# A change to a kernel

A Trainium2 kernel in Tile for eight cores. Each change is traced through the code before it is run; then its result is given, and at the end why.

## The inputs

From the reference program:

~~~python
kernel_name = 'mk_decoder_postln_d1_seqx_r4_b71158'
~~~

The reference program's inputs, by name, type and shape, before any split over the cores:

~~~text
x: bfloat16 [16, 256, 512]
ctx_2048: bfloat16 [16, 256, 512]
L0_attn_W_Q: bfloat16 [16, 512, 128]
L0_attn_W_K: bfloat16 [16, 512, 128]
L0_attn_W_V: bfloat16 [16, 512, 128]
L0_attn_W_O: bfloat16 [16, 128, 512]
L0_attn_b_Q: bfloat16 [16, 128]
L0_attn_b_K: bfloat16 [16, 128]
L0_attn_b_V: bfloat16 [16, 128]
L0_attn_b_O: bfloat16 [512]
L0_xattn_Wh: bfloat16 [4, 128, 128]
L0_xattn_wg_w: bfloat16 [512, 512]
L0_xattn_wo_w: bfloat16 [512, 512]
L0_xattn_gn_gamma: bfloat16 [512]
L0_xattn_gn_beta: bfloat16 [512]
L0_ffn_w1: bfloat16 [1408, 512]
L0_ffn_w2: bfloat16 [1408, 512]
L0_ffn_w3: bfloat16 [512, 1408]
~~~

## The kernel

This version passes the check below.

~~~python
import ml_dtypes
import numpy as np
import concourse.bass as bass
import concourse.tile as tile
from concourse import mybir
from concourse.libnrt import PhysicalAddress, get_dma_mask_from_physical, logical_to_physical_core_id
BF = mybir.dt.bfloat16
F32 = mybir.dt.float32
AF = mybir.ActivationFunctionType
OP = mybir.AluOpType
AX = mybir.AxisListType
ALL = [list(range(8))]
RANKS = ("core_a", "core_b", "hbm")
NH = 16
LAG = 3
RS = float(1.0 / np.sqrt(128.0))
def input_shard_spec():
    return {
        "x": (RANKS, None, None),
        "ctx_2048": (RANKS, None, None),
        "L0_ffn_w1": (RANKS, None),
        "L0_ffn_w2": (RANKS, None),
        "L0_ffn_w3": (RANKS, None),
    }
def _routes(arm):
    first = arm.logical - arm.logical % 8
    me = int(arm) % 128
    order = []
    for r in range(8):
        ph = logical_to_physical_core_id(first + r, arm.node_id_4, trn_type="TRN2")
        order.append((bin(get_dma_mask_from_physical(me, ph)).count("1"), r, ph))
    taken, res = 0, {}
    for _, r, ph in sorted(order):
        free = get_dma_mask_from_physical(me, ph) & ~taken
        eng = [e for e in range(16) if free >> e & 1][:2]
        m = sum(1 << e for e in eng)
        taken |= m
        pa = PhysicalAddress.from_phys(ph)
        res[r] = (pa.rid, pa.pnc, m)
    return arm.logical % 8, res
NARM = 256
def _die_routes(arm):
    first, r = arm.logical - arm.logical % 8, arm.logical % 8
    me = int(arm) % 128
    def pick(q, n, taken):
        ph = logical_to_physical_core_id(first + q, arm.node_id_4, trn_type="TRN2")
        free = get_dma_mask_from_physical(me, ph) & ~taken
        m = sum(1 << e for e in [e for e in range(16) if free >> e & 1][:n])
        pa = PhysicalAddress.from_phys(ph)
        return pa.rid, pa.pnc, m
    hop_a, taken = [pick(r ^ 4, 8, 0)], 0
    taken = hop_a[0][2]
    for q in range(4):
        hop_a.append(pick(r - r % 4 + q, 2, taken))
        taken |= hop_a[-1][2]
    hop_b, taken = [], 0
    for q in range(4):
        if q != r % 4:
            hop_b.append(pick(r - r % 4 + q, 4, taken))
            taken |= hop_b[-1][2]
    return r, hop_a, hop_b
I32 = mybir.dt.int32
NEWTON_S = 2.0 ** (-4.0 / 9.0)
NEWTON_K = float(0x5F3759DF) - (4.0 / 9.0) * 2 ** 23
def _route0(arm):
    ph = logical_to_physical_core_id(arm.logical - arm.logical % 8, arm.node_id_4, trn_type="TRN2")
    m = get_dma_mask_from_physical(int(arm) % 128, ph)
    m = sum(1 << e for e in [e for e in range(16) if m >> e & 1][:8])
    pa = PhysicalAddress.from_phys(ph)
    return pa.rid, pa.pnc, m
def _send(tc, cc, items):
    for arm in tc.SwitchCoreId([mybir.EngineType.Pool], n=NARM):
        me, res = _routes(arm)
        for k, src, dst in items:
            cc.remote_dma_fused([
                bass.RemoteDMATransfer(dma_engine_mask=m, pieces=[
                    ([a], [bass.Dst(d, rid=rid, pnc=pnc, write_sem=cc.sems[k].sem)])
                    for a, d in zip(src(r), dst(me), strict=True)])
                for r, (rid, pnc, m) in res.items()])
def _decay():
    gam = (1.0 - 2.0 ** (-5.0 - np.arange(4, dtype=np.float32))).astype(np.float32)
    idx = np.arange(256, dtype=np.float32)
    expo = idx[None, :] - idx[:, None]
    with np.errstate(over="ignore"):
        d = np.where(expo[None] <= 0, gam[:, None, None] ** expo[None], 0.0).astype(np.float32)
    return d / np.sqrt(d.sum(axis=-1, dtype=np.float32))[:, None, :]
def _decay_tables():
    d = _decay() * np.float32(RS)
    dt = d.transpose(0, 2, 1)
    e1 = dt[:, 0:128, 0:128].transpose(1, 0, 2).reshape(128, 8, 64).transpose(1, 0, 2)
    e2 = np.stack([dt[:, 0:128, 128:256], dt[:, 128:256, 128:256]], 0)
    e2 = e2.reshape(8, 128, 128)
    return np.ascontiguousarray(np.concatenate([e1, e2], axis=2), dtype=np.float32)
def _signs():
    pm = np.zeros((128, 114), dtype=ml_dtypes.bfloat16)
    for c0, n in ((0, 64), (64, 48)):
        pm[0:n, c0:c0 + n] = np.eye(n)
        pm[n:2 * n, c0:c0 + n] = -np.eye(n)
        pm[0:2 * n, 112 + (n == 48)] = np.repeat([1.0, -1.0], n)
    return pm
def kernel(tc: tile.TileContext, ins: dict, outs: list) -> None:
    nc = tc.nc
    out = outs[0]
    x, ctx = ins["x"], ins["ctx_2048"]
    WQ, WK, WV, WO = (ins["L0_attn_W_" + c] for c in "QKVO")
    vec, act, pe, pool, sp = nc.vector, nc.scalar, nc.tensor, nc.gpsimd, nc.sync
    q_i, k_i = np.arange(128)[:, None], np.arange(128)[None, :]
    tri = np.where(k_i <= q_i, 0.0, 1e5).astype(np.float32)
    mask_t = nc.inline_tensor(np.concatenate([tri, np.zeros((128, 128), np.float32), tri], 1), name="mask_t")
    id_t = nc.inline_tensor(np.eye(128, dtype=ml_dtypes.bfloat16), name="id_t")
    pm_t = nc.inline_tensor(_signs(), name="pm_t")
    dec_t = nc.inline_tensor(_decay_tables(), name="dec_t")
    with (
        tc.sbuf_pool(name="per", bufs=1) as per,
        tc.sbuf_pool(name="st", bufs=4) as stp,
        tc.psum_pool(name="ps", bufs=1) as ps,
        tc.manual_schedule(engines={mybir.EngineType.PE, mybir.EngineType.SP}),
    ):
        def T(shape, dt, name):
            return per.tile(shape, dt, name=name)
        early_cm = tc.sbuf_pool(name="early", bufs=1)
        early = early_cm.__enter__()
        def E(shape, dt, name):
            return early.tile(shape, dt, name=name)
        def mm_ps(shape=(128, 512), dt=F32):
            return ps.tile(list(shape), dt, name="mm", tag="mm", bufs=2)
        def ch_ps(shape=(128, 512), dt=F32):
            return ps.tile(list(shape), dt, name="ch", tag="ch", bufs=2)
        def sc_ps(shape=(128, 512), dt=F32):
            return ps.tile(list(shape), dt, name="sc", tag="sc", bufs=2)
        def tr_ps(shape):
            return ps.tile(list(shape), BF, name="tr", tag="tr", bufs=1)
        f4n = [0]
        def f4():
            f4n[0] += 1
            return per.tile([128, 2112], BF, name="f4", bufs=4)
        warm = E([128, 512], BF, "warm")
        vec.memset(warm[:], 0.0)
        wp = sc_ps()
        for _ in range(10):
            pe.matmul(wp[:], warm[:, 0:128], warm[:], start=True, stop=True)
        pid = nc.partition_id()
        wq, wkk, wv, bvb = {}, {}, {}, {}
        def ldw(src, h0, n, tag, bufs):
            return early.tile([128, n, 4, 128], BF, name=tag, bufs=bufs), src, h0
        def go(a, lo, hi, eng=sp):
            t, src, h0 = a
            eng.dma_start(out=t[:, lo:hi], in_=src[h0 + lo:h0 + hi].rearrange("h (p k) e -> p h (k e)", k=4))
        xb = T([128, 4, 512], BF, "xb")
        def load_x(s, eng=sp):
            for b in range(2):
                eng.dma_start(out=xb[:, 2 * b + s, :], in_=x[b, s * 128:(s + 1) * 128, :])
        def load_v(ph, g):
            a = ldw(WV, 4 * g, 4, "wv", 3)
            wv[ph, g] = a[0]
            go(a, 0, 4)
            if ph == 0:
                sp.dma_start(out=bvb[:, g * 512:(g + 1) * 512],
                             in_=ins["L0_attn_b_V"][4 * g:4 * g + 4, :].rearrange("h e -> (h e)").unsqueeze(0).to_broadcast([128, 512]))
        bvb = T([128, 2048], BF, "bvb")
        ident = T([128, 128], BF, "ident")
        msk = T([128, 384], F32, "msk")
        def load_heads(ph, h, first=False):
            a, c = ldw(WQ, h, 2, "wq", 3), ldw(WK, h, 2, "wkk", 3)
            wq[ph, h // 2], wkk[ph, h // 2] = a[0], c[0]
            if first:
                go(a, 0, 1, act)
                go(c, 0, 1)
                go(a, 1, 2, act)
                go(c, 1, 2)
            else:
                go(a, 0, 2)
                go(c, 0, 2)
        sp.dma_start(out=xb[:, 0, :], in_=x[0, 0:128, :])
        act.dma_start(out=xb[:, 2, :], in_=x[1, 0:128, :])
        sp.dma_start(out=ident[:], in_=id_t[:, :])
        load_heads(0, 0, True)
        vecs = E([40, 128], BF, "vecs")
        for n, c in enumerate("QK"):
            pool.dma_start(out=vecs[n * 16:(n + 1) * 16, :], in_=ins["L0_attn_b_" + c][:, :])
        pool.dma_start(out=vecs[32:36, :], in_=ins["L0_xattn_gn_gamma"][:].rearrange("(h e) -> h e", h=4))
        pool.dma_start(out=vecs[36:40, :], in_=ins["L0_xattn_gn_beta"][:].rearrange("(h e) -> h e", h=4))
        sp.dma_start(out=msk[:], in_=mask_t[:, :])
        load_v(0, 0)
        load_heads(0, 2)
        load_heads(0, 4)
        load_v(0, 1)
        wo = T([128, NH, 512], BF, "wo")
        w1s, w3t = f4(), f4()
        w1a = w1s[:, 0:1024].rearrange("p (n d) -> p n d", n=2)
        w1b = w1s[0:96, 1024:2048].rearrange("p (n d) -> p n d", n=2)
        w3s = w3t[:, 0:1408]
        pm = E([128, 114], BF, "pm")
        mine8 = E([128, 3, 704], BF, "mine8")
        mine = [mine8[:, n, :] for n in range(3)]
        def load_ffn():
            for n, nm in enumerate(("L0_ffn_w1", "L0_ffn_w2")):
                sp.dma_start(out=w1a[:, n, :], in_=ins[nm][0:128, :])
                for k in range(2):
                    sp.dma_start(out=w1b[48 * k:48 * k + 48, n, :], in_=ins[nm][128:176, :])
            for k in range(2):
                sp.dma_start(out=w3s[64 * k:64 * k + 64, :], in_=ins["L0_ffn_w3"][:, :])
            sp.dma_start(out=pm[:], in_=pm_t[:, :])
        cb = {}
        whx = E([128, 4, 128], BF, "whx")
        bo = T([128, 512], BF, "bo")
        wg = T([128, 4, 512], BF, "wg")
        wox = T([128, 4, 512], BF, "wox")
        dec = T([128, 192], F32, "dec")
        def load_ctx(k):
            if k == 0:
                sp.dma_start(out=whx[:], in_=ins["L0_xattn_Wh"].rearrange("h d e -> d h e"))
            cb[k] = early.tile([128, 512], BF, name="cb", bufs=4)
            b, t = divmod(k, 2)
            sp.dma_start(out=cb[k][:], in_=ctx[b, t * 128:(t + 1) * 128, :])
        def load_wo(k):
            h = k * 4
            sp.dma_start(out=wo[:, h:h + 4, :], in_=WO[h:h + 4].rearrange("h e d -> e h d"))
        def load_rest():
            sp.dma_start(out=bo[:], in_=ins["L0_attn_b_O"][:].unsqueeze(0).to_broadcast([128, 512]))
            sp.dma_start(out=dec[:], in_=dec_t[bass.ds(pid, 1)].rearrange("o p f -> (o p) f"))
        def load_gate():
            sp.dma_start(out=wg[:], in_=ins["L0_xattn_wg_w"].rearrange("(h p) d -> p h d", p=128))
            sp.dma_start(out=wox[:], in_=ins["L0_xattn_wo_w"].rearrange("(h p) d -> p h d", p=128))
        nident = E([128, 128], BF, "nident")
        vec.tensor_scalar(nident[:], ident[:], -1.0, None, OP.mult)
        ones = T([128, 128], BF, "ones")
        vec.memset(ones[:], 1.0)
        onesf = T([128, 128], F32, "onesf")
        vec.memset(onesf[:], 1.0)
        xT = early.tile([128, 4, 2, 2, 128], BF, name="xT")
        def x_trans(s, bs=(0, 1)):
            for b in bs:
                tp = ch_ps((128, 4, 128), BF)
                for dk in range(4):
                    pe.transpose(tp[:, dk, :], xb[:, 2 * b + s, dk::4], ident[:])
                if s == 0 and b == 1:
                    act.copy(xT[:, :, s, b, :], tp[:])
                else:
                    vec.tensor_copy(xT[:, :, s, b, :], tp[:])
        x_trans(0)
        tp = tr_ps((128, 40))
        pe.transpose(tp[:], vecs[:], ident[0:40, 0:40])
        vT = T([128, 40], F32, "vT")
        vec.tensor_copy(vT[:], tp[:])
        nbq = T([128, 16], F32, "nbq")
        vec.tensor_scalar(nbq[:], vT[:, 0:16], -RS, None, OP.mult)
        qT, kT, vS, zT = {}, {}, {}, {}
        def qk_proj(s, h):
            qT[s, h] = per.tile([128, 2, 128], BF, name="qT", bufs=3)
            kT[s, h] = per.tile([128, 2, 128], BF, name="kT%d" % s, bufs=3 if s else NH)
            p = mm_ps((128, 2, 256))
            for n, w in enumerate((wq, wkk)):
                for dk in range(4):
                    pe.matmul(p[:, n, :], w[s, h // 2][:, h % 2, dk, :], xT[:, dk, s, :, :], start=dk == 0, stop=dk == 3)
            for n, (t, bias, scale) in enumerate(((qT[s, h], nbq[:, h:h + 1], -RS), (kT[s, h], vT[:, 16 + h:17 + h], 1.0))):
                d = t[:].rearrange("p b q -> p (b q)")
                if h % 2 == 0 or (s == 1 and 8 < h < 15):
                    act.activation(d, p[:, n, :], AF.Identity, bias=bias, scale=scale)
                else:
                    vec.tensor_scalar(d, p[:, n, :], scale, bias, OP.mult, OP.add)
        def v_proj(s, g, r):
            hi, b = divmod(r, 2)
            if r == 0:
                vS[s, g] = per.tile([128, 2, 512], BF, name="vS%d" % s, bufs=2 if s else 4)
            cs = slice(256 * hi, 256 * hi + 256)
            p = mm_ps((128, 256))
            for dk in range(4):
                pe.matmul(p[:], xT[:, dk, s, b, :], wv[s, g][:, 2 * hi:2 * hi + 2, dk, :], start=dk == 0, stop=dk == 3)
            vec.tensor_tensor(vS[s, g][:, b, cs], p[:], bvb[:, g * 512 + 256 * hi:g * 512 + 256 * hi + 256], OP.add)
        live = {}
        def attn_scores(s, h):
            w = 128 * (s + 1)
            lo = 128 * s
            sc = sc_ps((128, 2, 256))
            sm = stp.tile([128, 2], F32, name="sm")
            nm = stp.tile([128, 2], F32, name="nm")
            rs = stp.tile([128, 2], F32, name="rs")
            ms = per.tile([128, 2, 256], F32, name="ms", bufs=2)
            e = per.tile([128, 2, 256], BF, name="e", bufs=4)
            for b in range(2):
                for c in range(s + 1):
                    pe.matmul(sc[:, b, c * 128:(c + 1) * 128], qT[s, h][:, b, :], kT[c, h][:, b, :], start=True, stop=True)
            for b in range(2):
                vec.tensor_tensor_reduce(ms[:, b, 0:w], sc[:, b, 0:w], msk[:, lo:lo + w], 1.0, 3.0e38,
                                         OP.add, OP.min, nm[:, b:b + 1])
                act.activation(e[:, b, 0:w], ms[:, b, 0:w], AF.Exp, bias=nm[:, b:b + 1], scale=-1.0,
                               accum_out=sm[:, b:b + 1])
            vec.reciprocal(rs[:], sm[:])
            for b in range(2):
                vec.tensor_scalar(e[:, b, 0:w], e[:, b, 0:w], rs[:, b:b + 1], None, OP.mult)
            live[s, h] = e
        last = [None]
        def attn_t(s, h):
            e = live.pop((s, h))
            n = s + 1
            tp = tr_ps((128, 2, 2, 128))
            for b in range(2):
                for c in range(n):
                    pe.transpose(tp[:, c, b, :], e[:, b, c * 128:(c + 1) * 128], ident[:])
            eT = per.tile([128, 2, 2, 128], BF, name="eT", bufs=2)
            last[0] = vec.tensor_copy(eT[:, 0:n], tp[:, 0:n]).ins
            live[s, h] = eT
        lz = [None]
        def attn_z(s, h):
            eT = live.pop((s, h))
            n = s + 1
            z = ps.tile([128, 2, 128], F32, name="z", tag="z", bufs=1)
            hs = slice((h % 4) * 128, (h % 4 + 1) * 128)
            for b in range(2):
                for c in range(n):
                    pe.matmul(z[:, b, :], vS[c, h // 4][:, b, hs], eT[:, c, b, :], start=c == 0, stop=c == s)
            if h == 0:
                zT[s] = per.tile([128, NH, 2, 128], BF, name="zT", bufs=1)
            lz[0] = act.copy(zT[s][:, h], z[:]).ins
        gs = E([128, 8], F32, "gs")
        w1f, w2f = T([128, 4, 1408], BF, "w1f"), T([128, 4, 1408], BF, "w2f")
        w3q = T([128, 8, 11, 64], BF, "w3q")
        gall = E([128, 8, 8], F32, "gall")
        def gamma_abs(i):
            if i == 0:
                pool.memset(gs[:], 0.0)
            if i == 0 or i == 1:
                todo = ((128, w1a[:, i, :], i),)
            elif i == 2 or i == 3:
                todo = ((48, w1b[0:48, i - 2, :], 3 + i - 2),)
            else:
                k = i - 4
                todo = ((64, w3s[0:64, 512 * k:min(1408, 512 * k + 512)], (2, 5, 6)[k]),)
            for np_, w, col in todo:
                t = early.tile([128, 512], BF, name="qa", bufs=2)
                with tc.issue_after(lz[0]):
                    act.activation(t[0:np_, 0:w.shape[-1]], w, AF.Abs, accum_out=gs[0:np_, col:col + 1])
        def gamma_exchange():
            with tc.collective(replica_groups=ALL, shared_outs=[gall[:]], sems=1) as cc:
                inc = cc.remote_dma_broadcast_einops(gall[:], gs[:], remote_sem=cc.sems[0], repeat="R p f -> S p R f")
                cc.wait_inc(cc.sems[0], inc, acquire=[gall[:]])
        thr, nthr = E([128, 3], F32, "thr"), E([128, 3], F32, "nthr")
        qneg = {}
        qneg = {}
        sgn = E([128, 2], F32, "sgn")
        def qt_ps(dst, w, t):
            pe.matmul(dst, w, ident[:], start=True, stop=False)
            pe.matmul(dst, t, nident[:], start=False, stop=True)
        def quantize(k):
            if k == 0:
                p = tr_ps((128, 128)).bitcast(F32) if False else mm_ps((128, 64))
                pe.matmul(p[:], onesf[:], gall[:].rearrange("p r c -> p (r c)"), start=True, stop=True)
                tot = E([128, 8], F32, "tot")
                vec.tensor_reduce(tot[:], p[:].rearrange("p (r c) -> p c r", r=8), AX.X, OP.add)
                vec.tensor_tensor(thr[:, 2:3], tot[:, 2:3], tot[:, 5:6], OP.add)
                vec.tensor_tensor(thr[:, 2:3], thr[:, 2:3], tot[:, 6:7], OP.add)
                vec.tensor_tensor(thr[:, 0:2], tot[:, 0:2], tot[:, 3:5], OP.add)
                vec.tensor_scalar(thr[:], thr[:], 0.5 / (1408.0 * 512.0), 0.5e-8, OP.mult, OP.add)
                vec.tensor_scalar(nthr[:], thr[:], -1.0, None, OP.mult)
                vec.tensor_copy(sgn[:], pm[:, 112:114])
            elif k <= 2:
                n = k - 1
                t = early.tile([128, 512], BF, name="qn%d" % n, bufs=1)
                pool.tensor_scalar(t[:], w1a[:, n, :], nthr[:, n:n + 1], None, OP.is_lt)
                pool.tensor_scalar(w1a[:, n, :], w1a[:, n, :], thr[:, n:n + 1], None, OP.is_gt)
                pool.tensor_scalar(w1b[:, n, :], w1b[:, n, :], sgn[0:96, 1:2], thr[0:96, n:n + 1], OP.mult, OP.is_gt)
                qneg[n] = t
            elif k == 3:
                pool.tensor_scalar(w3s, w3s, sgn[:, 0:1], thr[:, 2:3], OP.mult, OP.is_gt)
            elif k <= 7:
                n, d0 = (k - 4) // 2, 2 * (k % 2)
                m3 = mine[n].rearrange("p (k c) -> p k c", k=4)
                tp = ch_ps((128, 2, 176))
                for dk in range(2):
                    ds = slice((d0 + dk) * 128, (d0 + dk + 1) * 128)
                    qt_ps(tp[:, dk, 0:128], w1a[:, n, ds], qneg[n][:, ds])
                    pe.matmul(tp[:, dk, 128:176], w1b[:, n, ds], pm[0:96, 64:112], start=True, stop=True)
                act.copy(m3[:, d0:d0 + 2, :], tp[:])
            elif k <= 9:
                lo, hi = (0, 6) if k == 8 else (6, 11)
                tp = ch_ps((128, 6, 64))
                for j in range(lo, hi):
                    pe.matmul(tp[:, j - lo, :], w3s[:, j * 128:(j + 1) * 128], pm[:, 0:64], start=True, stop=True)
                act.copy(mine[2].rearrange("p (j c) -> p j c", j=11)[:, lo:hi, :], tp[:, 0:hi - lo, :])
        qc = {}
        def quant_pieces(n, m):
            w = (w1f, w2f, w3q)[n]
            if n == 2:
                return [w[:, m].rearrange("p j c -> p (j c)")]
            return [w[:, dk, m * 176:(m + 1) * 176] for dk in range(4)]
        def quant_mine(n):
            return [mine[n]] if n == 2 else [mine[n][:, dk * 176:(dk + 1) * 176] for dk in range(4)]
        def quant_hop(h):
            if h == 0:
                qc["cm"] = tc.collective(replica_groups=ALL, shared_outs=[w1f[:], w2f[:], w3q[:]], sems=6)
                qc["cc"] = qc["cm"].__enter__()
            cc = qc["cc"]
            for arm in tc.SwitchCoreId([mybir.EngineType.Pool], n=NARM):
                me, hop_a, hop_b = _die_routes(arm)
                for n in range(3):
                    src = quant_mine(n) if h == 0 else quant_pieces(n, me ^ 4)
                    dst = quant_pieces(n, me if h == 0 else me ^ 4)
                    cc.remote_dma_fused([
                        bass.RemoteDMATransfer(dma_engine_mask=m, pieces=[
                            ([a], [bass.Dst(d, rid=rid, pnc=pnc, write_sem=cc.sems[3 * h + n].sem)])
                            for a, d in zip(src, dst, strict=True)])
                        for rid, pnc, m in (hop_b if h else hop_a)])
            for n, t in enumerate((w1f, w2f, w3q)):
                cc.wait_inc(cc.sems[3 * h + n], 12 if h else 16, acquire=[t[:]])
            if h == 1:
                qc["cm"].__exit__(None, None, None)
        cT = E([128, 4, 512], BF, "cT")
        gT = T([128, 4, 512], BF, "gT")
        vx = T([128, 2, 2, 4, 128], BF, "vx")
        whT = E([128, 4, 128], BF, "whT")
        mw = E([128, 4, 128], BF, "mw")
        def ctx_side(i):
            if i == -1:
                tp = ch_ps((128, 4, 128), BF)
                for h in range(4):
                    pe.transpose(tp[:, h, :], whx[:, h, :], ident[:])
                vec.tensor_copy(whT[:], tp[:])
            if i == 0:
                p = ch_ps((128, 4, 128))
                for h in range(4):
                    pe.matmul(p[:, h, :], whT[:, h, :], whT[:, h, :], start=True, stop=True)
                vec.tensor_copy(mw[:], p[:])
            if 1 <= i < 5:
                tt = i - 1
                tp = ch_ps((128, 4, 128), BF)
                for h in range(4):
                    pe.transpose(tp[:, h, :], cb[tt][:, h * 128:(h + 1) * 128], ident[:])
                vec.tensor_copy(cT[:, :, tt * 128:(tt + 1) * 128], tp[:])
            if 5 <= i < 9:
                h = i - 5
                p = ch_ps()
                pe.matmul(p[:], mw[:, h, :], cT[:, h, :], start=True, stop=True)
                act.copy(gT[:, h, :], p[:])
            if 9 <= i < 13:
                tt = i - 9
                p = ch_ps((128, 4, 128))
                for h in range(4):
                    pe.matmul(p[:, h, :], cT[:, h, tt * 128:(tt + 1) * 128], whx[:, h, :], start=True, stop=True)
                act.copy(vx[:, tt // 2, tt % 2], p[:])
        mhalf = T([128, 2], F32, "mhalf")
        vec.memset(mhalf[:], -0.5)
        def rstd_of(mv, eps, n, on_pool=False):
            if on_pool:
                ve = stp.tile([128, n], F32, name="ve")
                vec.tensor_scalar(ve[:], mv[:, :, 1], eps, None, OP.add)
                r = stp.tile([128, n], F32, name="rstd")
                pool.tensor_tensor(r[:], ve[:], mhalf[:, 0:n], OP.pow)
                return r
            ve = stp.tile([128, n], F32, name="ve")
            vec.tensor_scalar(ve[:], mv[:, :, 1], eps, None, OP.add)
            r = stp.tile([128, n], F32, name="rstd")
            vec.tensor_scalar(r[:].bitcast(I32), ve[:].bitcast(I32), -0.5, NEWTON_K, OP.mult, OP.add)
            sc = NEWTON_S
            for _ in range(2):
                t = stp.tile([128, n], F32, name="nt")
                if n == 1:
                    vec.scalar_tensor_tensor(t[:], r[:], ve[:], r[:], OP.mult, OP.mult)
                else:
                    vec.tensor_tensor(t[:], r[:], r[:], OP.mult)
                    vec.tensor_tensor(t[:], t[:], ve[:], OP.mult)
                vec.scalar_tensor_tensor(r[:], t[:], -3.0 * sc * sc, r[:], OP.add, OP.mult)
                sc = -2.0 * sc ** 3
            return r
        def ln_stats(mv, k, src):
            st6 = stp.tile([128, 6], F32, name="st6")
            vec.bn_stats(st6[:], src)
            vec.bn_aggr(mv[:, k, :], st6[:])
        def ln_apply(dst, src, mv, rstd, k, on_act):
            if on_act:
                nb = stp.tile([128, 1], F32, name="nb")
                vec.scalar_tensor_tensor(nb[:], mv[:, k, 0:1], -1.0, rstd[:, k:k + 1], OP.mult, OP.mult)
                act.activation(dst, src, AF.Identity, bias=nb[:], scale=rstd[:, k:k + 1])
            else:
                vec.tensor_scalar(dst, src, mv[:, k, 0:1], rstd[:, k:k + 1], OP.subtract, OP.mult)
        def layernorm(dst, src, eps=1e-5, on_act=False, on_pool=False):
            mv = stp.tile([128, 1, 2], F32, name="mv")
            ln_stats(mv, 0, src)
            ln_apply(dst, src, mv, rstd_of(mv, eps, 1, on_pool), 0, on_act)
        x1 = f4()[:, 0:2048].rearrange("p (s b d) -> p s b d", s=2, b=2)
        x1T = f4()[:, 0:2048].rearrange("p (k s b d) -> p k s b d", k=4, s=2, b=2)
        wT = f4()[:, 0:2048].rearrange("p (k s d) -> p k s d", k=4, s=2)
        x2 = T([128, 2, 2, 512], BF, "x2")
        x2T = x1T
        wTb = T([128, 4, 2, 256], BF, "wTb")
        id2 = T([128, 128], BF, "id2")
        vec.tensor_scalar(id2[:], ident[:], 2.0, None, OP.mult)
        fin = x1
        xr = xb
        def fold_bo():
            for k in (0, 2, 1, 3):
                pool.tensor_tensor(xr[:, k, :], xb[:, k, :], bo[:], OP.add)
        def transp(dst, src, on_act=True):
            tp = ch_ps((128, 4, 128), BF)
            for h in range(4):
                pe.transpose(tp[:, h, :], src[:, h * 128:(h + 1) * 128], ident[:])
            if on_act:
                act.copy(dst, tp[:])
            else:
                vec.tensor_copy(dst, tp[:])
        op = {}
        def oproj(s, b, lo=0, hi=NH):
            if lo == 0:
                op[s, b] = mm_ps() if s else ch_ps()
                pe.matmul(op[s, b][:], ident[:], xr[:, 2 * b + s, :], start=True, stop=False)
            p = op[s, b]
            for h in range(lo, hi):
                pe.matmul(p[:], zT[s][:, h, b, :], wo[:, h, :], start=False, stop=h == NH - 1)
            if hi == NH and s == 0:
                with tc.high_priority():
                    layernorm(x1[:, s, b, :], p[:])
            elif hi == NH and b == 1:
                with tc.high_priority():
                    mv = stp.tile([128, 2, 2], F32, name="mv2")
                    for k in range(2):
                        ln_stats(mv, k, op[1, k][:])
                    rstd = rstd_of(mv, 1e-5, 2, True)
                    for k in (1, 0):
                        ln_apply(x1[:, 1, k, :], op[1, k][:], mv, rstd, k, k == 1)
        def x1_trans(s, b):
            transp(x1T[:, :, s, b, :], x1[:, s, b, :], on_act=b == 0)
        ex, aS, oS = {}, {}, {}
        def s_partial(s):
            nb = 1 + s
            w = 512 * nb
            sp_b = per.tile([128, 8, 128], BF, name="spb", bufs=1)
            rcv = per.tile([128, 8, 128], BF, name="rcv", bufs=1)
            flat = sp_b[:].rearrange("p r f -> p (r f)")
            for tb in range(nb):
                p = ch_ps((128, 4, 128))
                for h in range(4):
                    for b in range(2):
                        pe.matmul(p[:, h, :], gT[:, h, b * 256 + tb * 128:b * 256 + (tb + 1) * 128],
                                  x1T[:, h, s, b, :], start=b == 0, stop=b == 1)
                cp = act.copy if tb == s else vec.tensor_copy
                cp(flat[:, tb * 512:(tb + 1) * 512], p[:].rearrange("p h s -> p (h s)"))
            f = w // 8
            ex[s] = flat, rcv
        def s_send(s):
            f = 64 * (1 + s)
            flat, rcv = ex[s]
            rf = rcv[:].rearrange("p r f -> p (r f)")
            with tc.collective(replica_groups=ALL, shared_outs=[rcv[:]], sems=1) as cc:
                _send(tc, cc, [(0, lambda r: [flat[:, r * f:(r + 1) * f]], lambda m: [rf[:, m * f:(m + 1) * f]])])
                cc.wait_inc(cc.sems[0], 16, acquire=[rcv[:]])
        def s_reduce(s):
            f = 64 * (1 + s)
            rcv = ex[s][1][:].rearrange("p r f -> p (r f)")
            am = per.tile([128, 128], BF, name="am", bufs=1)
            aa = per.tile([128, 1024], BF, name="aa", bufs=1)
            sm = per.tile([128, 128], F32, name="ssum", bufs=1)
            p = ch_ps((128, 128))
            for r in range(8):
                pe.matmul(p[:, 0:f], ident[:], rcv[:, r * f:(r + 1) * f], start=r == 0, stop=r == 7)
            d = dec[:, 0:64] if s == 0 else dec[:, 64:192]
            vec.tensor_tensor(sm[:, 0:f], p[:, 0:f], d, OP.mult)
            sa = per.tile([128, 128], F32, name="sabs", bufs=1)
            vec.tensor_scalar(sa[:, 0:f], sm[:, 0:f], 1.0, None, OP.max)
            vec.scalar_tensor_tensor(am[:, 0:f], sm[:, 0:f], -1.0, sa[:, 0:f], OP.mult, OP.max)
            ex[s] = am, aa
        def s_gather(s):
            f = 64 * (1 + s)
            am, aa = ex[s]
            with tc.collective(replica_groups=ALL, shared_outs=[aa[:]], sems=1) as cc:
                _send(tc, cc, [(0, lambda r: [am[:, 0:f]], lambda m: [aa[:, m * f:(m + 1) * f]])])
                cc.wait_inc(cc.sems[0], 16, acquire=[aa[:]])
            aS[s] = aa[:]
        def w_gate(s, db):
            p = mm_ps((128, 2, 256)) if s else ch_ps((128, 2, 256))
            for d2 in range(2):
                for h in range(4):
                    pe.matmul(p[:, d2, :], wg[:, h, (db + d2) * 128:(db + d2 + 1) * 128],
                              x1T[:, h, s, :, :], start=h == 0, stop=h == 3)
            act.activation(wT[:, db:db + 2, s, :], p[:], AF.Relu)
            for h in range(db, db + 2):
                act.activation(wTb[:, h, s, :], wT[:, h, s, :], AF.Identity, scale=vT[:, 36 + h:37 + h])
                vec.tensor_scalar(wT[:, h, s, :], wT[:, h, s, :], vT[:, 32 + h:33 + h], None, OP.mult)
        def x_o(s):
            oh = [ch_ps((128, 2, 2, 128)) if s == 0 else sc_ps((128, 2, 2, 128)) for _ in range(2)]
            for h in range(4):
                for tb in range(2):
                    if s == 0:
                        lh = aS[0][:, h * 128:(h + 1) * 128] if tb == 0 else ones[:]
                    else:
                        lh = aS[1][:, tb * 512 + h * 128:tb * 512 + (h + 1) * 128]
                    pe.matmul(oh[h // 2][:, h % 2], lh, vx[:, :, tb, h, :], start=tb == 0, stop=tb == 1)
            oS[s] = oh
        yns, mvs = {}, {}
        def x_norm(s):
            oh = oS[s]
            mv = stp.tile([128, 2, 2], F32, name="mv2")
            for b in range(2):
                st12 = stp.tile([128, 2, 6], F32, name="st12")
                for hp in range(2):
                    vec.bn_stats(st12[:, hp, :], oh[hp][:, :, b, :])
                vec.bn_aggr(mv[:, b, :], st12[:].rearrange("p a b -> p (a b)"))
            rstd = rstd_of(mv, 1e-3, 2, s == 1)
            nb = stp.tile([128, 2], F32, name="nb2")
            vec.scalar_tensor_tensor(nb[:], mv[:, :, 0], -1.0, rstd[:], OP.mult, OP.mult)
            for b in range(2):
                yn = yns[s, b] = per.tile([128, 4, 128], BF, name="yn", bufs=2)
                vec.tensor_scalar(yn[:, 0:2, :], oh[0][:, :, b, :], mv[:, b, 0:1], rstd[:, b:b + 1], OP.subtract, OP.mult)
                act.activation(yn[:, 2:4, :], oh[1][:, :, b, :], AF.Identity, bias=nb[:, b:b + 1], scale=rstd[:, b:b + 1])
        gp = {}
        def x_gate(s, bs0=(0, 1)):
            if bs0[0] == 0:
                gp[s] = per.tile([128, 4, 2, 128], BF, name="pT", bufs=1)
            pT = gp[s]
            for b in bs0:
                yT = ch_ps((128, 4, 128), BF)
                for h in range(4):
                    pe.transpose(yT[:, h, :], yns[s, b][:, h, :], ident[:])
                yg = per.tile([128, 4, 128], BF, name="yg", bufs=2)
                bs = slice(b * 128, (b + 1) * 128)
                vec.tensor_tensor(yg[:], yT[:], wT[:, :, s, bs], OP.mult)
                vec.tensor_tensor(pT[:, :, b, :], yg[:], wTb[:, :, s, bs], OP.add)
        xo = {}
        def x_out(s, bs0=(0, 1)):
            pT = gp[s]
            if bs0[0] == 0:
                xo[s] = stp.tile([128, 2, 2], F32, name="mv2")
            mv = xo[s]
            pp = {}
            for b in bs0:
                p = pp[b] = ch_ps()
                pe.matmul(p[:], ident[:], x1[:, s, b, :], start=True, stop=False)
                for h in range(4):
                    pe.matmul(p[:], pT[:, h, b, :], wox[:, h, :], start=False, stop=h == 3)
                if s:
                    layernorm(x2[:, s, b, :], p[:], on_act=b == 1, on_pool=True)
                else:
                    ln_stats(mv, b, p[:])
            if s == 0:
                rstd = rstd_of(mv, 1e-5, 2)
                for b in (1, 0):
                    ln_apply(x2[:, s, b, :], pp[b][:], mv, rstd, b, b == 1)
        def x2_trans(s, bs0=(0, 1)):
            for b in bs0:
                transp(x2T[:, :, s, b, :], x2[:, s, b, :], on_act=b == 0 or s == 0)
        def wsl(w, dk, j):
            return w[:, dk, j * 128:(j + 1) * 128]
        hT, th = {}, []
        def hid(dst, p0, p1, shape):
            t = late.tile(shape, F32, name="th", bufs=3)
            tt = t[:] if len(shape) == 2 else t[:, 0:p0.shape[1]]
            act.activation(tt, p0, AF.Tanh, scale=0.5)
            last[0] = vec.scalar_tensor_tensor(dst, tt, 1.0, p1, OP.add, OP.mult).ins
        def ffn_a(j0, j1):
            for j in range(j0, j1):
                if j % 2 == 0:
                    hT[0, j // 2] = late.tile([128, 2, 256], BF, name="hA", bufs=6)
                p = (sc_ps((128, 2, 256)) if j < 2 else mm_ps((128, 2, 256)) if j > 3 else
                     ps.tile([128, 2, 256], F32, name=("tr", "z")[j - 2], tag=("tr", "z")[j - 2], bufs=1))
                for n, w in enumerate((w1f, w2f)):
                    for dk in range(4):
                        pe.matmul(p[:, n, :], wsl(w, dk, j), x2T[:, dk, 0, :, :], start=dk == 0, stop=dk == 3)
                hid(hT[0, j // 2][:, j % 2, :], p[:, 0, :], p[:, 1, :], [128, 256])
        def ffn_b(b, lo=0, hi=11):
            for j0 in range(lo, hi, 2):
                nj = min(2, 11 - j0)
                if j0 % 4 == 0:
                    hT[1 + b, j0 // 4] = late.tile([128, 4, 128], BF, name="hB", bufs=6)
                p = (mm_ps, sc_ps, ch_ps)[(1, 1, 2, 2, 0, 0)[j0 // 2] if b == 0 else j0 // 2 % 2 * 2]((128, 2, 2, 128))
                for jj in range(nj):
                    for n, w in enumerate((w1f, w2f)):
                        for dk in range(4):
                            pe.matmul(p[:, n, jj, :], wsl(w, dk, j0 + jj), x2T[:, dk, 1, b, :], start=dk == 0, stop=dk == 3)
                hid(hT[1 + b, j0 // 4][:, j0 % 4:j0 % 4 + nj, :], p[:, 0, 0:nj], p[:, 1, 0:nj], [128, 2, 128])
        fo = {}
        def ffn_out(s, b, lo=0, hi=11):
            if lo == 0:
                fo[s, b] = sc_ps() if s else mm_ps()
            p = fo[s, b]
            for j in range(lo, hi):
                lh = hT[0, j // 2][:, j % 2, b * 128:(b + 1) * 128] if s == 0 else hT[1 + b, j // 4][:, j % 4, :]
                pe.matmul(p[:], lh, w3q[:, :, j, :], start=j == 0, stop=j == 10)
            if hi == 11 and s == 1:
                ln3(s, b)
        def ln3(s, b):
            r3 = late.tile([128, 512], F32, name="r3", bufs=1)
            vec.scalar_tensor_tensor(r3[:], x2[:, s, b, :], 2.0, fo[s, b][:], OP.mult, OP.add)
            layernorm(fin[:, s, b, :], r3[:], 4e-5)
        def ffn_last():
            st = stp.tile([128, 2, 6], F32, name="st12")
            mv = stp.tile([128, 1, 2], F32, name="mv")
            pp = []
            for k in range(2):
                cs = slice(256 * k, 256 * k + 256)
                p = sc_ps((128, 256)) if k == 0 else ch_ps((128, 256))
                pe.matmul(p[:], id2[:], x2[:, 1, 1, cs], start=True, stop=False)
                for j in range(11):
                    pe.matmul(p[:], hT[2, j // 4][:, j % 4, :], w3q[:, 4 * k:4 * k + 4, j, :], start=False, stop=j == 10)
                vec.bn_stats(st[:, k, :], p[:])
                pp.append(p)
            vec.bn_aggr(mv[:, 0, :], st[:].rearrange("p a b -> p (a b)"))
            rstd = rstd_of(mv, 4e-5, 1, True)
            for k in (1, 0):
                ln_apply(fin[:, 1, 1, 256 * k:256 * k + 256], pp[k][:], mv, rstd, 0, k == 1)
        def sem_of(k, me):
            return k + (k == 3) * ((me > 3) + (me > 5))
        def emit(cc, pieces):
            for arm in tc.SwitchCoreId([mybir.EngineType.Pool], n=NARM):
                me, res = _routes(arm)
                rid, pnc, m = _route0(arm)
                for s, b in pieces:
                    k = 2 * s + b
                    d = ev[k][:, me, :]
                    nh = 2 if k == 3 else 1
                    w = 512 // nh
                    if me:
                        for i in range(nh):
                            cs = slice(i * w, i * w + w)
                            cc.remote_dma_fused([bass.RemoteDMATransfer(
                                dma_engine_mask=m, srcs=[fin[:, s, b, cs]],
                                dsts=[bass.Dst(d[:, cs], rid=rid, pnc=pnc, write_sem=cc.sems[sem_of(k, me)].sem)])])
                    elif k == 3:
                        cc.wait_entry_barrier(synchronizes=[fin[:, s, b, :]])
                        cc.wait_inc(cc.sems[3], 3 * 16, acquire=[ev[k][:, 1:4, :]])
                        cc.wait_inc(cc.sems[4], 2 * 16, acquire=[ev[k][:, 4:6, :]])
                        cc.wait_inc(cc.sems[5], 2 * 16, acquire=[ev[k][:, 6:8, :]])
                    else:
                        cc.wait_entry_barrier(synchronizes=[fin[:, s, b, :]])
                        cc.wait_inc(cc.sems[k], 7 * 8, acquire=[ev[k][:, 1:8, :]])
        def store(pieces):
            ov = out.rearrange("(r b) s d -> s r b d", b=2)
            with tc.If(pid == 0):
                for s, b in pieces:
                    k = 2 * s + b
                    sl = slice(s * 128, (s + 1) * 128)
                    sp.dma_start(out=ov[sl, 0, b, :], in_=fin[:, s, b, :])
                    if k == 3:
                        sp.dma_start(out=ov[sl, 4:6, b, :], in_=ev[k][:, 4:6, :])
                        sp.dma_start(out=ov[sl, 1:4, b, :], in_=ev[k][:, 1:4, :])
                        sp.dma_start(out=ov[sl, 6:8, b, :], in_=ev[k][:, 6:8, :])
                    else:
                        sp.dma_start(out=ov[sl, 1:8, b, :], in_=ev[k][:, 1:8, :])
        def hp(f, *a):
            with tc.high_priority():
                return f(*a)
        def step(g):
            if 0 <= g - LAG < 2 * NH:
                attn_t(*divmod(g - LAG, NH))
            if g < 2 * NH:
                qk_proj(*divmod(g, NH))
            if 0 <= g - 1 < 2 * NH:
                attn_scores(*divmod(g - 1, NH))
            q, r = divmod(g - 1, 4)
            if 0 <= q < 8:
                v_proj(q // 4, q % 4, r)
            for f, *a in mid.get(g, ()):
                f(*a)
            if 0 <= g - LAG < 2 * NH:
                attn_z(*divmod(g - LAG, NH))
            if g % 2 == 0 and g // 2 + 3 < NH:
                k = g // 2 + 3
                load_heads(k // 8, 2 * (k % 8))
            if g % 4 == 2 and g // 4 + 2 < 8:
                k = g // 4 + 2
                load_v(k // 4, k % 4)
        def drain(g):
            attn_t(*divmod(g - LAG, NH))
            if g == 32:
                attn_scores(1, NH - 1)
                v_proj(1, 3, 3)
                oproj(1, 0, 0, 13)
            if g == 33:
                oproj(1, 1, 0, 13)
            if g == 34:
                for b in range(2):
                    oproj(1, b, 13, 15)
            attn_z(*divmod(g - LAG, NH))
        loads = {0: load_ffn, 3: lambda: load_ctx(0), 5: lambda: load_ctx(1), 6: lambda: load_x(1), 7: lambda: (load_ctx(2), load_ctx(3)),
                 8: lambda: load_wo(0),
                 9: lambda: load_wo(1), 11: lambda: load_wo(2), 12: lambda: load_wo(3), 10: load_rest,
                 16: load_gate}
        mid = {
            10: [(ctx_side, 9)], 11: [(ctx_side, 10)], 12: [(ctx_side, 11)], 13: [(ctx_side, 12)],
            14: [(ctx_side, 5)], 15: [(ctx_side, 6)], 16: [(ctx_side, 7)], 17: [(ctx_side, 8)],
            18: [(quantize, 4)], 19: [(quantize, 5)], 20: [(quantize, 6)], 21: [(x1_trans, 0, 1)],
            22: [(hp, s_partial, 0), (s_send, 0)], 23: [(w_gate, 0, 0)], 25: [(w_gate, 0, 2)],
        }
        plan = {
            5: [(gamma_abs, 0)], 6: [(gamma_abs, 1)], 7: [(gamma_abs, 2), (ctx_side, -1)], 8: [(gamma_abs, 3), (ctx_side, 0)],
            9: [(gamma_abs, 4), (ctx_side, 1)], 10: [(gamma_abs, 5), (ctx_side, 2)],
            11: [(gamma_abs, 6), (gamma_exchange,), (ctx_side, 3)], 12: [(ctx_side, 4)],
            13: [(x_trans, 1, (0,))], 14: [(x_trans, 1, (1,)), (fold_bo,)],
            15: [(quantize, 0), (quantize, 1), (quantize, 2), (quantize, 3)],
            18: [(oproj, 0, 0)], 19: [(oproj, 0, 1)], 20: [(x1_trans, 0, 0)], 21: [(quantize, 7)],
            22: [(quantize, 8)], 23: [(quantize, 9)], 24: [(hp, s_reduce, 0), (s_gather, 0)],
            25: [(quant_hop, 0)], 26: [(x_o, 0), (x_norm, 0)],
            28: [(quant_hop, 1)], 29: [(x_gate, 0, (0,))], 30: [(x_gate, 0, (1,))], 31: [(x_out, 0)],
        }
        for g in range(2 * NH):
            step(g)
            if g in loads:
                loads[g]()
            for f, *a in plan.get(g, ()):
                f(*a)
        early_cm.__exit__(None, None, None)
        late_cm = tc.sbuf_pool(name="late", bufs=1, reuse_waits="tile")
        late = late_cm.__enter__()
        for g in range(2 * NH, 2 * NH + LAG):
            drain(g)
        hp(x2_trans, 0)
        oproj(1, 0, 15)
        oproj(1, 1, 15)
        ffn_a(0, 3)
        hp(x1_trans, 1, 1)
        hp(x1_trans, 1, 0)
        ffn_a(3, 4)
        hp(s_partial, 1)
        s_send(1)
        w_gate(1, 0)
        w_gate(1, 2)
        ffn_a(4, 6)
        hp(s_reduce, 1)
        s_gather(1)
        ffn_a(6, 10)
        hp(x_o, 1)
        hp(x_norm, 1)
        ffn_a(10, 11)
        ffn_out(0, 0)
        hp(x_gate, 1, (0,))
        hp(x_gate, 1, (1,))
        ffn_out(0, 1, 0, 3)
        hp(x_out, 1, (0,))
        hp(x_out, 1, (1,))
        ffn_out(0, 1, 3, 9)
        hp(x2_trans, 1, (0,))
        ffn_out(0, 1, 9)
        ev = {}
        for k in range(4):
            ev[k] = late.tile([128, 8, 512], BF, name="ev%d" % k)[:]
        with tc.collective(replica_groups=ALL, shared_outs=[ev[k] for k in range(4)], sems=6) as cc:
            ffn_b(0, 0, 2)
            hp(x2_trans, 1, (1,))
            ln3(0, 0)
            ln3(0, 1)
            ffn_b(0, 2)
            emit(cc, [(0, 0), (0, 1)])
            ffn_out(1, 0)
            ffn_b(1)
            emit(cc, [(1, 0)])
            ffn_last()
            emit(cc, [(1, 1)])
        store([(0, 0), (0, 1), (1, 0), (1, 1)])
        late_cm.__exit__(None, None, None)
~~~

## The check

Each version is built for the chip and then run in the instruction-level simulator with its race detector on. The run must end, and the outputs must be finite and agree with the reference within bounds. A version can fail by a data race, a semaphore race, a deadlock, NaN or inf, wrong values, a read of memory that it has not written, or a refusal by the build. The simulator fills memory that was never written with NaN and refuses most reads of bytes that still belong to an earlier tile. Tile gives a tile its slot at its first write; tiles of one tag take their slots in the order in which the code first writes them, while other ready work may be reordered; a deadlock over slots is found when the kernel is built. The race detector takes semaphore waits and drains, with what follows from them, as order. Queue order serves between TensorE's matmuls and transposes, except in the row-tile case below; on another engine it does not order a compute instruction's write after an earlier compute instruction's read, whatever the distance. It also counts as data races, when nothing orders them, two engines on one PSUM bank and 32-partition quadrant, reads included; two matmuls from different row tiles of one tiling mode into one bank and quadrant; and two Pool instructions in which different Q7 cores both read or both write the same 16 partitions, the cores being counted from each operand's start partition. A wait on an engine's compute instruction covers its earlier compute instructions. Most reads of SBUF or PSUM bytes last written under another tensor's name are refused, padding included.

## Change 1, to the kernel above

~~~diff
--- before.py
+++ after.py
@@ -776,8 +776,8 @@
         mid = {
             10: [(ctx_side, 9)], 11: [(ctx_side, 10)], 12: [(ctx_side, 11)], 13: [(ctx_side, 12)],
             14: [(ctx_side, 5)], 15: [(ctx_side, 6)], 16: [(ctx_side, 7)], 17: [(ctx_side, 8)],
-            18: [(quantize, 4)], 19: [(quantize, 5)], 20: [(quantize, 6)], 21: [(x1_trans, 0, 1)],
-            22: [(hp, s_partial, 0), (s_send, 0)], 23: [(w_gate, 0, 0)], 25: [(w_gate, 0, 2)],
+            19: [(oproj, 0, 1)], 20: [(quantize, 5)], 21: [(x1_trans, 0, 1)],
+            22: [(hp, s_partial, 0), (s_send, 0)], 23: [(w_gate, 0, 0)], 24: [(quantize, 9)], 25: [(w_gate, 0, 2)],
         }
         plan = {
             5: [(gamma_abs, 0)], 6: [(gamma_abs, 1)], 7: [(gamma_abs, 2), (ctx_side, -1)], 8: [(gamma_abs, 3), (ctx_side, 0)],
@@ -785,8 +785,8 @@
             11: [(gamma_abs, 6), (gamma_exchange,), (ctx_side, 3)], 12: [(ctx_side, 4)],
             13: [(x_trans, 1, (0,))], 14: [(x_trans, 1, (1,)), (fold_bo,)],
             15: [(quantize, 0), (quantize, 1), (quantize, 2), (quantize, 3)],
-            18: [(oproj, 0, 0)], 19: [(oproj, 0, 1)], 20: [(x1_trans, 0, 0)], 21: [(quantize, 7)],
-            22: [(quantize, 8)], 23: [(quantize, 9)], 24: [(hp, s_reduce, 0), (s_gather, 0)],
+            18: [(oproj, 0, 0)], 19: [(quantize, 4)], 20: [(x1_trans, 0, 0)], 21: [(quantize, 6)],
+            22: [(quantize, 7)], 23: [(quantize, 8)], 24: [(hp, s_reduce, 0), (s_gather, 0)],
             25: [(quant_hop, 0)], 26: [(x_o, 0), (x_norm, 0)],
             28: [(quant_hop, 1)], 29: [(x_gate, 0, (0,))], 30: [(x_gate, 0, (1,))], 31: [(x_out, 0)],
         }
~~~

### Trace

1. The diff, hunk by hunk.
   - Hunk 1, `mid`: `quantize 4` leaves 18. `quantize 5` moves 19 to 20, replacing `quantize 6`. `(oproj, 0, 1)` enters at 19 and `(quantize, 9)` at 24. Touched: PSUM tag `ch` (2 slots), `zT`, `xr`, `wo`, `x1`, `w1a`, `w1b`, `qneg`, `w3s`, `mine`.
   - Hunk 2, `plan`: `quantize 4` lands at 19, 6 at 21, 7 at 22, 8 at 23; `oproj(0,1)` leaves 19 and `quantize 9` leaves 23. Touched: `ch`, `w1a`, `w1b`, `qneg`, `w3s`, `mine`. No shape, semaphore count or operand changes.

2. Is every call still made once? The new positions are q4 plan 19, q5 mid 20, q6 plan 21, q7 plan 22, q8 plan 23, q9 mid 24; `oproj(0,0)` is plan 18 and `oproj(0,1)` mid 19. None is lost or doubled, and q0 to q3 stay at plan 15.

3. Does `oproj(0,1)` read a finished `zT[0]`? `mid` runs before `attn_z` of the same step. At g=19, `attn_z` handles divmod(16,16) = (1,0). Head (0,15) ran at g=18, where `act.copy(zT[s][:, h], z[:])` was issued. All sixteen heads are therefore written earlier in the code, and Tile makes the matmul wait for the copy. `xr` comes from `fold_bo` at 14, and the last quarter of `wo` from `load_wo(3)` at 12.

4. `zT` has `bufs=1`, and `zT[1]` is first written by `attn_z(1,0)` at 19. Could that overwrite `zT[0]` or block? The readers of `zT[0]` are the two `oproj(0,·)` calls, and both now precede that z matmul in PE's manual order. The copy into `zT[1]` waits for PE work already ahead. Previously the second reader came after the z matmul, so the slot hand-over is now simpler.

5. `ch` order on PE, by hand:
   - 18: oproj00.
   - 19: oproj01, q4.
   - 20: q5, x1T(0,0).
   - 21: x1T(0,1), q6.
   - 22: s_partial, q7.
   - 23: w_gate(0,0), q8.
   - 24: q9, s_reduce.
   - 25: w_gate(0,2).
   - 26: two for x_o.

   With two slots, each tile needs the release of one of the tiles that hold them; if they are released in order, q4 needs the layernorm of oproj00; q5 that of oproj01; x1T(0,0) the q4 copy. Does a release depend on a later PE instruction? The layernorms need only their own `p`; the quantize copies need only their own matmuls and `mine`. x1T(0,0) reads x1 from oproj00, already past. No such cycle appears here.

6. Is there a hidden slot dependency? `f4` has `bufs=4` but five tiles: `w1s`, `w3t`, `x1`, `x1T`, `wT`. `wT` is first written by `w_gate(0,0)` at mid 23, through `act.activation(wT[:, db:db+2, s, :], ...)`, and takes a slot given up by an earlier tile. `w1s` is read by q4 to q7 through `w1a` and `w1b`. q7 is now at plan 22, one place before mid 23. Its matmuls precede the gate matmuls on PE, so `w1s` can be released in time. `w3t` is still read by q8 and q9 afterwards, but q7's end frees the `w1s` slot. Had q7 gone past 23, `w_gate`'s activation would wait for it while `ch` filled; it has not.

7. Do gate writes damage late quantize reads? The fifth tile waits for every accessor of `w1s`, Pool's threshold writes and q7's PE reads included. q8 and q9 read `w3s`, whose own tile remains live.

8. q9 at mid 24 and `quant_hop(0)` at plan 25: `quant_mine(2)` sends `mine[2]`, columns 0 to 5 from q8 and 6 to 10 from q9, both earlier. `mine[0]` and `mine[1]` are filled by q4/q5 and q6/q7: `d0 = 2*(k%2)` gives dk 0 and 2. The sends follow the copies by Tile's dependency. The `early` pool closes after the loop.

9. q9 precedes it on PE, so its slot does not depend on that data. The remote data needs `s_partial` at 22 on every core, which needs x1T only. No circle among the cores.

10. PSUM accumulation: each moved call issues its whole group inside one `ch` tile, and the Trainium skill's PSUM page says a `first_mm` clears bits only in its own bank and written quadrants. In q4 to q7 each `qt_ps` pair finishes before the next start, so no open partial sum is cleared. `oproj(0,1)` has its own bank, apart from the `z` tag.

11. Forecast: no data race, unwritten read or slot cycle was found. The riskiest access is `wT` taking `w1s`'s slot, closed by `22: [(quantize, 7)]` standing before `23: [(w_gate, 0, 0)]`; next is `zT`, closed by `oproj(0,1)` preceding `attn_z(1,0)`. The version should pass.

Verdict before the run: it passes the check (chance of passing: 93 in 100).

### Result

The version passed the check.

## Why change 1 passed

A near version read memory that it had not written, or went out of bounds:

~~~text
concourse.bass_interp.WorkerFailure: Worker process crashed during simulation: 1 (exit code 1), 2 (exit code 1), 3 (exit code 1), 4 (exit code 1), 5 (exit code 1), 6 (exit code 1), 7 (exit code 1), 8 (exit code 1)
Worker 1 raised RuntimeError: Attempt to read data for sbuf tensor zT_362 (id: 86) accessed memory that's uninitialized
(The other workers' errors are in this exception's `raised`, and on stderr.)
~~~

From that version to this one:

~~~diff
--- before.py
+++ after.py
@@ -777,6 +777,6 @@
             10: [(ctx_side, 9)], 11: [(ctx_side, 10)], 12: [(ctx_side, 11)], 13: [(ctx_side, 12)],
             14: [(ctx_side, 5)], 15: [(ctx_side, 6)], 16: [(ctx_side, 7)], 17: [(ctx_side, 8)],
-            18: [(oproj, 0, 0)], 19: [(oproj, 0, 1)], 20: [(quantize, 6)], 21: [(x1_trans, 0, 1)],
-            22: [(hp, s_partial, 0), (s_send, 0)], 23: [(w_gate, 0, 0)], 25: [(w_gate, 0, 2)],
+            19: [(oproj, 0, 1)], 20: [(quantize, 5)], 21: [(x1_trans, 0, 1)],
+            22: [(hp, s_partial, 0), (s_send, 0)], 23: [(w_gate, 0, 0)], 24: [(quantize, 9)], 25: [(w_gate, 0, 2)],
         }
         plan = {
@@ -786,6 +786,6 @@
             13: [(x_trans, 1, (0,))], 14: [(x_trans, 1, (1,)), (fold_bo,)],
             15: [(quantize, 0), (quantize, 1), (quantize, 2), (quantize, 3)],
-            18: [(quantize, 4)], 19: [(quantize, 5)], 20: [(x1_trans, 0, 0)], 21: [(quantize, 7)],
-            22: [(quantize, 8)], 23: [(quantize, 9)], 24: [(hp, s_reduce, 0), (s_gather, 0)],
+            18: [(oproj, 0, 0)], 19: [(quantize, 4)], 20: [(x1_trans, 0, 0)], 21: [(quantize, 6)],
+            22: [(quantize, 7)], 23: [(quantize, 8)], 24: [(hp, s_reduce, 0), (s_gather, 0)],
             25: [(quant_hop, 0)], 26: [(x_o, 0), (x_norm, 0)],
             28: [(quant_hop, 1)], 29: [(x_gate, 0, (0,))], 30: [(x_gate, 0, (1,))], 31: [(x_out, 0)],
~~~

The change could most easily break the order between `oproj(0, ·)` and the last head of `zT[0]`. In `step`, the `mid` calls run before `attn_z`, and `plan` runs after the whole step.

`attn_z(0,15)` runs at g = 15 + `LAG` = 18, and `oproj` reads `zT[s][:, h, b, :]` for all of `range(lo, hi)`, 0 to 15. So 18 is too early for `oproj` in `mid`, but right in `plan`. Here `18: [(oproj, 0, 0)]` stands in `plan`, and `19: [(oproj, 0, 1)]` in `mid` comes a step after head 15's `act.copy` was issued.

The near version put `18: [(oproj, 0, 0)]` in `mid`. Its message names `zT_362` as uninitialized. It does not name the reader, but the code leaves one: only `oproj` reads `zT`, and at `mid` 18 the `oproj(0,0)` matmul of head 15 reads the one head not yet written. `oproj(0,1)` stands at `mid` 19 in both versions, and the other lines that differ move only `quantize` calls, which do not touch `zT`.

The deciding rule comes from the code's call order together with the check's refusal of unwritten reads: Tile makes a read wait for writes already traced, not for a later one. Keeping `oproj(0,1)` at `mid` 19 is also safe for the single `zT` slot, because both readers precede `attn_z(1,0)`.

On a chip. No chip run of this version is shown, and a pass in the simulator leaves that open.

The trace in hindsight. The forecast was right. Step 3 decided it: it placed head (0,15) at g=18 and `mid` before `attn_z`, so `oproj(0,1)` at 19 reads written heads. It applied this in words only to `oproj(0,1)`; that `oproj(0,0)` follows through `plan` 18 is left implicit.

Step 9 is false in "needs x1T only": `s_partial` also multiplies by `gT`, filled by `ctx_side` 5 to 8 at steps 14 to 17, so no circle arises. Step 8's "columns 0 to 5" and "6 to 10" of `mine[2]` are the blocks `j`, each 64 columns wide; its conclusion stands.

Step 6 took the `w1s` slot for `wT` without a printed allocator rule; the tile order and last readers support it. The pass settles that this build finds no slot cycle in the `ch` order of step 5 or in `f4`.

To carry over. When a call moves between a list run inside a step and one run after it, check by step number that the last producer of every slice it reads is issued before it, here head 15 at g = 15 + `LAG`.
